# A change to a kernel

A Trainium2 kernel in raw Bass. Each change is traced through the code before it is run; then its result is given, and at the end why.

## The inputs

The reference program's inputs, by name, type and shape:

~~~text
x: float32 [128, 64, 512]
adj: float32 [64, 64]
L0_gnn_bias: float32 [512]
L1_gnn_W_lang: float32 [512, 512]
L1_gnn_W_grav: float32 [512, 512]
L1_gnn_W_V: float32 [512, 512]
L1_gnn_W_O: float32 [512, 512]
L1_gnn_gate_logit: float32 []
L1_gnn_log_sigma: float32 []
~~~

## The kernel

This version passes the check below. Parts that the changes do not touch are left out, as marked.

~~~python
import concourse.bass as bass
from concourse import mybir
from contextlib import ExitStack
def bass_two_layer_graph_resnorm(
    nc: bass.Bass,
    x: bass.AP,
    adj: bass.AP,
    bias: bass.AP,
    w_lang: bass.AP,
    w_grav: bass.AP,
    w_v: bass.AP,
    w_o: bass.AP,
    gate_logit: bass.AP,
    log_sigma: bass.AP,
    out: bass.AP,
):
    fp32 = mybir.dt.float32
    fp32r = mybir.dt.float32r
    ALU = mybir.AluOpType
    ACT = mybir.ActivationFunctionType
    ROW = mybir.AxisListType.X
    B, N, D = x.shape
    R = 128
    NP = 4
    NG = B * N // (R * NP)
    DC = D // R
    GT = NP * R
    LN_EPS = 1e-5
    EPS = 1e-8
    L, G = 0, 1
    NBLK = DC * (DC + 1) // 2
    ROW_AT = [i * DC - i * (i - 1) // 2 for i in range(DC)]
    PROJ = [(L, 3), (L, 0), (L, 2), (L, 1), (G, 3), (G, 0), (G, 2), (G, 1)] + [("u", t) for t in range(NP)]
    NPROJ = len(PROJ)
    WARM_UP = 27
    NRING = 3
    NSETUP = 2 * DC + 2 * DC
    def ring_of(k):
        return (NSETUP + k) % NRING
    x_v = x.rearrange("(g a t) n f -> g a n t f", a=2, t=NP)
    out_v = out.rearrange("(g a h c) n f -> g a h (c n) f", a=2, h=2, c=2)
    ctx = ExitStack()
    with ctx:
        def sb(name, shape, dt=fp32):
            return ctx.enter_context(nc.sbuf_tensor(name, shape, dt))
        def pb(name):
            return ctx.enter_context(nc.psum_tensor(name, [R, 512], fp32))
        def sem(name):
            return ctx.enter_context(nc.semaphore(name))
        def half(i):
            return slice(i * N, (i + 1) * N)
        ident = sb("ident", [R, R])
        ident_c = sb("ident_c", [R, N])
        off_diag = sb("off_diag", [R, N])
        adj_c = sb("adj_c", [R, N])
        mask = sb("mask", [R, N])
        mix = sb("mix", [R, N])
        bias_bc = sb("bias_bc", [R, D])
        gates = sb("gates", [R, 2])
        gate_e = sb("gate_e", [R, 2])
# ... lines 61 to 67 left out
        M_lo = sb("M_lo", [R, DC, D], fp32r)
        x_sb = [sb(f"x_sb{i}", [R, NP, D]) for i in range(2)]
        h_sb = [sb(f"h_sb{i}", [R, NP, D]) for i in range(3)]
        hT_hi = [sb(f"hT_hi{i}", [R, DC, GT], fp32r) for i in range(2)]
        hT_lo = [sb(f"hT_lo{i}", [R, DC, GT], fp32r) for i in range(2)]
        hT = [sb(f"hT{i}", [R, DC, GT]) for i in range(2)]
        yT = sb("yT", [R, DC, 2, GT])
        u_sb = sb("u_sb", [R, NP, D])
        P_sb = sb("P_sb", [R, 2, 2, 2, N])
        diag_scr = sb("diag_scr", [R, 2 * 2 * 2, N])
# ... lines 78 to 81 left out
        X = sb("X", [R, 2, NP, N])
        XW = sb("XW", [R, 2, NP, N])
        K_sb = sb("K_sb", [R, NP, N])
        KT = sb("KT", [R, 2, R])
# ... lines 86 to 111 left out
        ring = [pb(f"ring{i}") for i in range(NRING)]
        bank_y = [pb(f"bank_y{a}") for a in range(2)]
        bank_z = [pb(f"bank_z{a}") for a in range(2)]
        bank_s = pb("bank_s")
# ... lines 116 to 137 left out
        y_added = sem("y_added")
# ... lines 139 to 148 left out
        proj_done = sem("proj_done")
        proj_out = sem("proj_out")
        gram_done = sem("gram_done")
        p_copied = sem("p_copied")
# ... lines 153 to 158 left out
        inv_ready = sem("inv_ready")
# ... lines 160 to 162 left out
        s2_done = sem("s2_done")
        x0_done = sem("x0_done")
        xl_done = sem("xl_done")
        exp_done = sem("exp_done")
# ... lines 167 to 173 left out
        kt_done = sem("kt_done")
        kt_copied = sem("kt_copied")
        ku_done = sem("ku_done")
        z_added = sem("z_added")
        z_counted = sem("z_counted")
        z_stats = sem("z_stats")
# ... lines 180 to 182 left out
        o_ready = sem("o_ready")
        o_last_ready = sem("o_last_ready")
        stored = [sem(f"stored{p}") for p in range(NP)]
        block = ctx.enter_context(nc.Block())
        def parts(hi, lo, hi2, lo2):
            return [(hi, hi2), (hi, lo2), (lo, hi2)]
        def settle(engine):
            engine.nop(nofuse=True)
        @block.sync
        def _(sp):
            def load_x(g, done, t=slice(0, NP)):
                for a in range(2):
                    sp.dma_start(x_sb[g % 2][half(a), t, :], x_v[g][a][:, t, :]).then_inc(done, 16)
            def load_w(i, w):
                sp.dma_start(w_raw[i], w.rearrange("(c p) d -> p c d", p=R)).then_inc(w_loaded[i], 16)
            load_x(0, x0_loaded[0], slice(0, 2))
            for c in range(2):
                sp.dma_start(adj_c[half(c), :], adj).then_inc(adj_loaded, 16)
            load_w(0, w_lang)
            sp.dma_start(bias_bc[:, :], bias.partition_broadcast(R)).then_inc(bias_loaded, 16)
            load_x(0, x0_loaded[1], slice(2, 4))
            sp.dma_start(gates[:, 0:1], gate_logit.partition_broadcast(R)).then_inc(gates_loaded, 16)
            sp.dma_start(gates[:, 1:2], log_sigma.partition_broadcast(R)).then_inc(gates_loaded, 16)
            load_w(1, w_grav)
            load_w(3, w_o)
            load_w(2, w_v)
            load_x(1, x_loaded[1])
            def load(g):
                sp.wait_ge(l0_done, NP * g - NP)
                load_x(g, x_loaded[g % 2])
            def store(g):
                for p in range(NP):
                    if g == NG - 1 and p == NP - 1:
                        sp.wait_ge(o_last_ready, 1)
                    else:
                        sp.wait_ge(o_ready, NP * g + p + 1)
                    sp.dma_start(out_v[g][p % 2][p // 2], h_sb[g % 3][:, p, :]).then_inc(stored[p], 16)
            load(2)
            load(3)
            for g in range(NG):
                if g + 4 < NG:
                    load(g + 4)
                store(g)
            for p in range(NP):
                sp.wait_ge(stored[p], 16 * NG)
        @block.tensor
        def _(pe):
            def layer0(g, h):
                if g == 0:
                    pe.wait_ge(x0_loaded[h], 32)
                else:
                    pe.wait_ge(x_loaded[g % 2], 32 * ((g + 1) // 2))
                if h:
                    pe.wait_ge(y_added, NP * g + 2)
                elif g > 0:
                    pe.wait_ge(hT_split, NP * g - 2)
                    pe.wait_ge(hT_copied, NP * g - 2)
                    if g > 1:
                        pe.wait_ge(x0_done, g - 1)
                for c in range(2):
                    for a in range(2):
                        last = pe.matmul(bank_y[a][half(c), :], mix[half(a), :], x_sb[g % 2][half(a), 2 * h + c, :],
                                         start=True, stop=True, tile_position=(a * N, c * N))
                last.then_inc(l0_done, 2)
            def transpose_h(g, p):
                pe.wait_ge(h_ready, NP * g + p + 1)
                if p < 2:
                    pe.wait_ge(y_added, NP * g + NP)
                elif g > 1:
                    pe.wait_ge(z_added, NP * g - NP)
                elif g == 1:
                    pe.wait_ge(hT_split, p + 1)
                    pe.wait_ge(hT_copied, p + 1)
                for i in range(DC):
                    s = slice(i * R, (i + 1) * R)
                    last = pe.transpose(hT_bank[p][:, s], h_sb[g % 3][:, p, s], ident[:, :])
                last.then_inc(hT_done, 1)
            def project(g, k):
                kind, j = PROJ[k]
                par = g % 2
                if k == 0:
                    pe.wait_ge(hT_split, NP * g + NP)
                if g == 0 and k < NRING:
                    pe.wait_ge(setup_split, NSETUP - NRING + 1 + k)
                else:
                    pe.wait_ge(proj_out, NPROJ * g + k - NRING + 1)
                if kind == "u":
                    s = slice(j * R, (j + 1) * R)
                    terms = [(a[:, i, s], b[:, i, :]) for i in range(DC)
                             for a, b in parts(hT_hi[par], hT_lo[par], M_hi, M_lo)]
                else:
                    terms = [(a[:, ROW_AT[i] + j - i, :], b[:, i, :]) for i in range(j + 1)
                             for a, b in parts(T_hi[kind], T_lo[kind], hT_hi[par], hT_lo[par])]
                for n, (a, b) in enumerate(terms):
                    last = pe.matmul(ring[ring_of(k)][:, :], a, b, start=n == 0, stop=n == len(terms) - 1)
                last.then_inc(proj_done, 1)
            def gram(g):
                pe.wait_ge(proj_out, NPROJ * g + 2 * DC)
                pe.wait_ge(hT_copied, NP * g + NP)
                if g > 0:
                    pe.wait_ge(kt_copied, g)
                for h in range(2):
                    for a in range(2):
                        for i in range(DC):
                            for c in range(2):
                                t = slice((4 * h + 2 * c + a) * N, (4 * h + 2 * c + a + 1) * N)
                                last = pe.matmul(p_ps[half(c), h, :, a, :], hT[g % 2][:, i, t], yT[:, i, :, t],
                                                 start=i == 0, stop=i == DC - 1, tile_position=(0, c * N))
                last.then_inc(gram_done, 1)
            def transpose_p(g):
                pe.wait_ge(p_copied, g + 1)
                pe.wait_ge(shift_done, g + 1)
                for h in range(2):
                    for s in (L, G):
                        last = pe.transpose(pt_ps[:, h, s, :], P_sb[:, h, s, :, :].rearrange("r a j -> r (a j)"),
                                            ident[:, :])
                last.then_inc(pt_done, 1)
            def rows(g):
                pe.wait_ge(inv_ready, g + 1)
                if g < NG - 1:
                    pe.wait_ge(hT_split, NP * g + NP + 1)
                    pe.wait_ge(hT_copied, NP * g + NP + 1)
                for h in range(2):
                    last = pe.transpose(row_ps[:, h, :], inv_rep[:, 2 * h:2 * h + 2, :].rearrange("r a j -> r (a j)"),
                                        ident[:, :])
                last.then_inc(rows_done, 1)
            def transpose_k(g):
                pe.wait_ge(k_done, g + 1)
                for h in range(2):
                    last = pe.transpose(kt_ps[:, h, :], K_sb[:, 2 * h:2 * h + 2, :].rearrange("r a j -> r (a j)"),
                                        ident[:, :])
                last.then_inc(kt_done, 1)
            def apply_k(g, h):
                pe.wait_ge(kt_copied, g + 1)
                pe.wait_ge(proj_out, NPROJ * g + 2 * DC + 2 * h + 2)
                if h:
                    pe.wait_ge(z_added, NP * g + 2)
                elif g < NG - 1:
                    pe.wait_ge(hT_split, NP * g + 2 * NP)
                    pe.wait_ge(hT_copied, NP * g + 2 * NP)
                else:
                    pe.wait_ge(z_added, NP * g)
                for c in range(2):
                    for a in range(2):
                        last = pe.matmul(bank_z[a][half(c), :], KT[half(a), h, half(c)], u_sb[half(a), 2 * h + c, :],
                                         start=True, stop=True, tile_position=(a * N, c * N))
                last.then_inc(ku_done, 2)
            def step(g, tail=True):
                project(g, 0)
                project(g, 1)
                project(g, 2)
                if tail:
                    transpose_k(g - 1)
                layer0(g + 1, 0)
                if tail:
                    apply_k(g - 1, 0)
                project(g, 3)
                project(g, 4)
                project(g, 5)
                layer0(g + 1, 1)
                if tail:
                    apply_k(g - 1, 1)
                project(g, 6)
                transpose_h(g + 1, 0)
                project(g, 7)
                project(g, 8)
                gram(g)
                transpose_h(g + 1, 1)
                project(g, 9)
                transpose_h(g + 1, 2)
                transpose_p(g)
                transpose_h(g + 1, 3)
                project(g, 10)
                project(g, 11)
                rows(g)
            at = 0
            def setup(cols, terms, split_by=None, split_before=0):
                nonlocal at
                if at >= NRING:
                    pe.wait_ge(setup_split, at - NRING + 1)
                for n, (a, b) in enumerate(terms):
                    if split_by is not None and n % 3 == 0:
                        pe.wait_ge(split_by, split_before + n // 3 + 1)
                    last = pe.matmul(ring[at % NRING][:, 0:cols], a, b, start=n == 0, stop=n == len(terms) - 1)
                last.then_inc(setup_done, 1)
                at += 1
            pe.wait_ge(ident_ready, 2)
            for _ in range(WARM_UP):
                pe.transpose(bank_s[:, 0:R], ident[:, :], ident[:, :])
            pe.wait_ge(mix_steps, 4)
            for s in (L, G):
                layer0(0, s)
                for i in range(DC):
                    setup(D - i * R, [(a[:, e, i * R:(i + 1) * R], b[:, e, i * R:D]) for e in range(DC)
                                      for a, b in parts(W_hi[s], W_lo[s], W_hi[s], W_lo[s])],
                          w_lo_done if i == 0 else None, DC * s)
            pe.wait_ge(w_loaded[3], 16)
            for e in range(DC):
                if e == NRING:
                    transpose_h(0, 0)
                pe.wait_ge(setup_split, at - NRING + 1)
                for f in range(DC):
                    last = pe.transpose(ring[at % NRING][:, f * R:(f + 1) * R],
                                        w_raw[3][:, f, e * R:(e + 1) * R], ident[:, :])
                last.then_inc(setup_done, 1)
# ... lines 388 to 391 left out
            for i in range(DC):
                setup(D, [(a[:, e, i * R:(i + 1) * R], b[:, e, :]) for e in range(DC)
                          for a, b in parts(W_hi[2], W_lo[2], W_hi[3], W_lo[3])],
                      setup_split if i == 0 else None, 2 * DC)
            step(0, tail=False)
            for g in range(1, NG - 1):
                step(g)
            g = NG - 1
            project(g, 0)
            project(g, 1)
            project(g, 2)
            transpose_k(g - 1)
            project(g, 3)
            project(g, 4)
            project(g, 5)
            project(g, 6)
            project(g, 7)
            apply_k(g - 1, 0)
            gram(g)
            apply_k(g - 1, 1)
            project(g, 8)
            transpose_p(g)
            project(g, 9)
            rows(g)
            project(g, 10)
            project(g, 11)
            transpose_k(g)
            apply_k(g, 0)
            apply_k(g, 1)
        @block.scalar
        def _(act):
            def copy(dst, src, scale=1.0):
                return act.activation(dst, src, ACT.Copy, scale=scale)
            def hT_view(t, p):
                return t[:, :, :].rearrange("f i (t a n) -> f i t a n", a=2, n=N)[:, :, p // 2 * 2:p // 2 * 2 + 2,
                                                                                 p % 2, :]
            def normalise_h(g, p):
                act.wait_ge(y_scale, 2 * g + p // 2 + 1)
                act.activation(h_sb[g % 3][:, p, :], h_sb[g % 3][:, p, :], ACT.Identity, scale=y_rs[:, p:p + 1],
                               bias=y_nb[:, p:p + 1]).then_inc(h_ready, 1)
            def hi_hT(g, p):
                act.wait_ge(hT_done, NP * g + p + 1)
                copy(hT_view(hT_hi[g % 2], p),
                     hT_bank[p][:, :].rearrange("f (i c n) -> f i c n", i=DC, c=2)).then_inc(hT_hi_done, 1)
            def copy_hT(g, p):
                act.wait_ge(hT_done, NP * g + p + 1)
                copy(hT_view(hT[g % 2], p),
                     hT_bank[p][:, :].rearrange("f (i c n) -> f i c n", i=DC, c=2)).then_inc(hT_copied, 1)
            def evict(g, k):
                kind, j = PROJ[k]
                act.wait_ge(proj_done, NPROJ * g + k + 1)
                dst = u_sb[:, j, :] if kind == "u" else yT[:, j, kind, :]
                copy(dst, ring[ring_of(k)][:, :]).then_inc(proj_out, 1)
            def copy_p(g):
                act.wait_ge(gram_done, g + 1)
                if g > 0:
                    act.wait_ge(s2_done, g)
                copy(P_sb[:, :, :, :, :].rearrange("r h s a j -> r (h s a j)"), bank_s[:, :]).then_inc(p_copied, 1)
            def exp_g(g):
                act.wait_ge(s2_done, g + 1)
                act.activation(E_g[:, :, :, :], S2[:, :, G, :, :], ACT.Exp, scale=inv_2s2[:, 0:1]).then_inc(exp_done, 1)
            def copy_kt(g):
                act.wait_ge(kt_done, g + 1)
                copy(KT[:, :, :], kt_ps).then_inc(kt_copied, 1)
            def normalise_out(g, p):
                act.wait_ge(z_scale, 2 * g + p // 2 + 1)
                act.activation(h_sb[g % 3][:, p, :], h_sb[g % 3][:, p, :], ACT.Identity, scale=z_rs[:, p:p + 1],
                               bias=z_nb[:, p:p + 1]).then_inc(o_ready, 1)
            def step(g, tail=True):
                evict(g, 0)
                evict(g, 1)
                if tail:
                    copy_kt(g - 1)
                evict(g, 2)
                evict(g, 3)
                evict(g, 4)
                normalise_h(g + 1, 0)
                evict(g, 5)
                normalise_h(g + 1, 1)
                hi_hT(g + 1, 0)
                evict(g, 6)
                copy_hT(g + 1, 0)
                evict(g, 7)
                evict(g, 8)
                if tail:
                    normalise_out(g - 1, 0)
                    normalise_out(g - 1, 1)
                normalise_h(g + 1, 2)
                normalise_h(g + 1, 3)
                copy_p(g)
                copy_hT(g + 1, 1)
                hi_hT(g + 1, 1)
                evict(g, 9)
                if tail:
                    normalise_out(g - 1, 2)
                copy_hT(g + 1, 2)
                hi_hT(g + 1, 2)
                hi_hT(g + 1, 3)
                evict(g, 10)
                copy_hT(g + 1, 3)
                evict(g, 11)
                if tail:
                    normalise_out(g - 1, 3)
                exp_g(g)
            def hi_weight(i):
                act.wait_ge(w_loaded[i], 16)
                for c in range(DC):
                    copy(W_hi[i][:, c, :], w_raw[i][:, c, :]).then_inc(w_hi_done, 1)
            def hi_row(s, i):
                at = DC * s + i
                act.wait_ge(setup_done, at + 1)
                bank = ring[at % NRING]
                last = copy(T_hi[s][:, ROW_AT[i], :], bank[:, 0:R])
                if i < DC - 1:
                    last = copy(T_hi[s][:, ROW_AT[i] + 1:ROW_AT[i] + DC - i, :],
                                bank[:, R:D - i * R].rearrange("p (b c) -> p b c", c=R), scale=2.0)
                last.then_inc(setup_hi, 1)
            def hi_value(dst, at):
                for i in range(DC):
                    act.wait_ge(setup_done, at + i + 1)
                    copy(dst[:, i, :], ring[(at + i) % NRING][:, :]).then_inc(setup_hi, 1)
            hi_weight(0)
            act.wait_ge(gates_loaded, 32)
# ... lines 515 to 518 left out
            for i in range(1, DC):
                hi_row(L, i)
            normalise_h(0, 0)
            normalise_h(0, 1)
            hi_weight(2)
            for i in range(DC):
                hi_row(G, i)
                if i >= 2:
                    normalise_h(0, i)
            hi_value(W_hi[3], 2 * DC)
            for p in range(NP):
                copy_hT(0, p)
                hi_hT(0, p)
            hi_value(M_hi, 3 * DC)
            step(0, tail=False)
            for g in range(1, NG - 1):
                step(g)
            g = NG - 1
            evict(g, 0)
            copy_kt(g - 1)
            evict(g, 1)
            evict(g, 2)
            evict(g, 3)
            evict(g, 4)
            evict(g, 5)
            evict(g, 6)
            evict(g, 7)
            copy_p(g)
            normalise_out(g - 1, 0)
            evict(g, 8)
            evict(g, 9)
            exp_g(g)
            copy_kt(g)
            normalise_out(g - 1, 1)
            evict(g, 10)
            evict(g, 11)
            normalise_out(g - 1, 2)
            normalise_out(g - 1, 3)
            normalise_out(g, 0)
            normalise_out(g, 1)
            normalise_out(g, 2)
        @block.vector
        def _(dve):
            def hT_view(t, p):
                return t[:, :, :].rearrange("f i (t a n) -> f i t a n", a=2, n=N)[:, :, p // 2 * 2:p // 2 * 2 + 2,
                                                                                 p % 2, :]
            def add_y(g, p):
                dve.wait_ge(l0_done, NP * g + p // 2 * 2 + 2)
                if g > 2:
                    dve.wait_ge(stored[p], 16 * g - 32)
                dve.tensor_tensor(h_sb[g % 3][:, p, :], bank_y[p % 2][:, :], bias_bc[:, :],
                                  ALU.add).then_inc(y_added, 1)
            def count_y(g, h):
                for p in (2 * h, 2 * h + 1):
                    dve.wait_ge(y_added, NP * g + p + 1)
                    dve.bn_stats(y_bn[:, p, :], h_sb[g % 3][:, p, :]).then_inc(y_counted, 1)
                dve.wait_ge(y_counted, NP * g + 2 * h + 2)
                settle(dve)
                for p in (2 * h, 2 * h + 1):
                    last = dve.bn_aggr(y_mv[:, p, :], y_bn[:, p, :])
                last.then_inc(y_stats, 1)
            def lo_hT(g, p):
                dve.wait_ge(hT_hi_done, NP * g + p + 1)
                dve.wait_ge(hT_copied, NP * g + p + 1)
                dve.tensor_tensor(hT_view(hT_lo[g % 2], p), hT_view(hT[g % 2], p), hT_view(hT_hi[g % 2], p),
                                  ALU.subtract).then_inc(hT_split, 1)
            def diagonals(g):
                dve.wait_ge(p_copied, g + 1)
                dve.tensor_tensor(diag_scr[:, :, :], P_sb[:, :, :, :, :].rearrange("r h s a j -> r (h s a) j"),
                                  ident_c[:, :].unsqueeze(1).broadcast_to([R, 8, N]), ALU.mult).then_inc(diag_done, 1)
                dve.wait_ge(diag_done, g + 1)
                if g > 0:
                    dve.wait_ge(floors_ready, g)
                dve.tensor_reduce(sq[:, :, :, :].rearrange("r h s a -> r (h s a)"), diag_scr[:, :, :], ROW,
                                  ALU.add).then_inc(sq_done, 1)
            def shift(g):
                dve.wait_ge(sq_done, g + 1)
                settle(dve)
                dve.tensor_tensor(P_sb[:, :, G, :, :], P_sb[:, :, G, :, :],
                                  sq[:, :, G, :].unsqueeze(3).broadcast_to([R, 2, 2, N]),
                                  ALU.subtract).then_inc(shift_done, 1)
            def add_p(g):
                dve.wait_ge(pt_done, g + 1)
                for c in range(2):
                    for a in range(2):
                        last = dve.tensor_tensor(S2[half(c), :, :, a, :], pt_ps[half(a), :, :, half(c)],
                                                 P_sb[half(c), :, :, a, :], ALU.add)
                last.then_inc(s2_done, 1)
            def weigh(g):
                dve.wait_ge(rows_done, g + 1)
                dve.wait_ge(s2_done, g + 1)
                for c in range(2):
                    for a in range(2):
                        last = dve.scalar_tensor_tensor(X0[half(c), :, a, :], S2[half(c), :, L, a, :], 0.0,
                                                        row_ps[half(a), :, half(c)], ALU.max, ALU.mult)
                last.then_inc(x0_done, 1)
                dve.wait_ge(x0_done, g + 1)
                dve.tensor_tensor(X[:, L, :, :], X0[:, :, :, :].rearrange("r h a j -> r (h a) j"),
                                  mask[:, :].unsqueeze(1).broadcast_to([R, NP, N]), ALU.mult).then_inc(xl_done, 1)
            def coefficients(g):
                dve.wait_ge(exp_done, g + 1)
                dve.scalar_tensor_tensor(X[:, G, :, :], E_g[:, :, :, :].rearrange("r h a j -> r (h a) j"), 1.0,
                                         mask[:, :].unsqueeze(1).broadcast_to([R, NP, N]), ALU.min,
                                         ALU.mult).then_inc(xg_done, 1)
                dve.wait_ge(xg_done, g + 1)
                dve.wait_ge(xl_done, g + 1)
                dve.tensor_reduce(sums[:, :, :].rearrange("r s p -> r (s p)"),
                                  X[:, :, :, :].rearrange("r s p j -> r (s p) j"), ROW, ALU.add).then_inc(sums_done, 1)
                dve.wait_ge(sums_done, g + 1)
                dve.wait_ge(floors_ready, g + 1)
                settle(dve)
                dve.tensor_tensor(dens[:, :, :], sums[:, :, :], floors[:, :, :], ALU.max).then_inc(dens_done, 1)
                dve.wait_ge(dens_done, g + 1)
                dve.reciprocal(recs[:, :, :], dens[:, :, :]).then_inc(recs_done, 1)
                dve.wait_ge(recs_done, g + 1)
                dve.tensor_tensor(coef[:, :, :], recs[:, :, :], mixw[:, :, :], ALU.mult).then_inc(coef_done, 1)
            def combine(g):
                dve.wait_ge(coef_done, g + 1)
                settle(dve)
                dve.tensor_tensor(XW[:, :, :, :].rearrange("r s p j -> r (s p) j"),
                                  X[:, :, :, :].rearrange("r s p j -> r (s p) j"),
                                  coef[:, :, :].rearrange("r s p -> r (s p)").unsqueeze(2).broadcast_to([R, 8, N]),
                                  ALU.mult).then_inc(xw_done, 1)
                dve.wait_ge(xw_done, g + 1)
                if g > 0:
                    dve.wait_ge(kt_done, g)
                dve.tensor_tensor(K_sb[:, :, :], XW[:, L, :, :], XW[:, G, :, :], ALU.add).then_inc(k_done, 1)
            def add_z(g, p):
                dve.wait_ge(ku_done, NP * g + p // 2 * 2 + 2)
                dve.tensor_tensor(h_sb[g % 3][:, p, :], bank_z[p % 2][:, :], h_sb[g % 3][:, p, :],
                                  ALU.add).then_inc(z_added, 1)
            def count_z(g, p):
                dve.wait_ge(z_added, NP * g + p + 1)
                dve.bn_stats(z_bn[:, p, :], h_sb[g % 3][:, p, :]).then_inc(z_counted, 1)
            def gather_z(g, h):
                dve.wait_ge(z_counted, NP * g + 2 * h + 2)
                if g > 0:
                    dve.wait_ge(z_scale, 2 * g - 1 + h)
                settle(dve)
                for p in (2 * h, 2 * h + 1):
                    last = dve.bn_aggr(z_mv[:, p, :], z_bn[:, p, :])
                last.then_inc(z_stats, 1)
            def step(g, tail=True):
                add_y(g + 1, 0)
                add_y(g + 1, 1)
                if tail:
                    add_z(g - 1, 0)
                count_y(g + 1, 0)
                if tail:
                    count_z(g - 1, 0)
                    add_z(g - 1, 1)
                add_y(g + 1, 2)
                if tail:
                    add_z(g - 1, 2)
                add_y(g + 1, 3)
                if tail:
                    count_z(g - 1, 1)
                    gather_z(g - 1, 0)
                    count_z(g - 1, 2)
                count_y(g + 1, 1)
                if tail:
                    add_z(g - 1, 3)
                    count_z(g - 1, 3)
                diagonals(g)
                lo_hT(g + 1, 0)
                shift(g)
                if tail:
                    gather_z(g - 1, 1)
                lo_hT(g + 1, 1)
                add_p(g)
                lo_hT(g + 1, 2)
                lo_hT(g + 1, 3)
                weigh(g)
                coefficients(g)
                combine(g)
# ... lines 694 to 697 left out
            dve.wait_ge(adj_loaded, 32)
            dve.tensor_tensor(mix[:, :], adj_c[:, :], adj_c[:, :], ALU.mult).then_inc(mix_steps, 1)
            dve.wait_ge(mix_steps, 3)
            dve.tensor_tensor(mix[:, :], mix[:, :], ident_c[:, :], ALU.add).then_inc(mix_steps, 1)
            dve.tensor_tensor(mask[:, :], adj_c[:, :], off_diag[:, :], ALU.mult).then_inc(mix_steps, 1)
            def lo_weight(i, first, end):
                at = (0, 1, 2)[i]
                for c in range(first, end):
                    dve.wait_ge(w_hi_done, DC * at + c + 1)
                    dve.tensor_tensor(W_lo[i][:, c, :], w_raw[i][:, c, :], W_hi[i][:, c, :],
                                      ALU.subtract).then_inc(w_lo_done, 1)
            def lo_row(s, i):
                at = DC * s + i
                dve.wait_ge(setup_hi, at + 1)
                bank = ring[at % NRING]
                first = ROW_AT[i]
                last = dve.tensor_tensor(T_lo[s][:, first, :], bank[:, 0:R], T_hi[s][:, first, :], ALU.subtract)
                if i < DC - 1:
                    b = slice(first + 1, first + DC - i)
                    last = dve.scalar_tensor_tensor(
                        T_lo[s][:, b, :], bank[:, R:D - i * R].rearrange("p (b c) -> p b c", c=R), 2.0,
                        T_hi[s][:, b, :], ALU.mult, ALU.subtract)
                last.then_inc(setup_split, 1)
            def lo_value(hi, lo, at):
                for i in range(DC):
                    dve.wait_ge(setup_hi, at + i + 1)
                    dve.tensor_tensor(lo[:, i, :], ring[(at + i) % NRING][:, :], hi[:, i, :],
                                      ALU.subtract).then_inc(setup_split, 1)
            lo_weight(0, 0, DC)
            dve.wait_ge(bias_loaded, 16)
            add_y(0, 0)
            add_y(0, 1)
            lo_row(L, 0)
            count_y(0, 0)
            lo_weight(1, 0, 2)
            lo_row(L, 1)
# ... lines 734 to 747 left out
            dve.wait_ge(gate_steps, 3)
            add_y(0, 2)
            add_y(0, 3)
            count_y(0, 1)
            for i in range(DC):
                lo_row(G, i)
# ... lines 754 to 757 left out
            lo_value(M_hi, M_lo, 3 * DC)
            step(0, tail=False)
            for g in range(1, NG - 1):
                step(g)
            g = NG - 1
            add_z(g - 1, 0)
            add_z(g - 1, 1)
            diagonals(g)
            shift(g)
            count_z(g - 1, 0)
            count_z(g - 1, 1)
            gather_z(g - 1, 0)
            add_z(g - 1, 2)
            add_p(g)
            weigh(g)
            coefficients(g)
            combine(g)
            add_z(g - 1, 3)
            count_z(g - 1, 2)
            count_z(g - 1, 3)
            gather_z(g - 1, 1)
            add_z(g, 0)
            add_z(g, 1)
            count_z(g, 0)
            count_z(g, 1)
            add_z(g, 2)
            gather_z(g, 0)
            count_z(g, 2)
            add_z(g, 3)
            count_z(g, 3)
            gather_z(g, 1)
            dve.wait_ge(z_scale, 2 * g + 2)
            settle(dve)
            last_rows = h_sb[g % 3][:, NP - 1, :]
            dve.tensor_scalar(last_rows, last_rows, z_rs[:, NP - 1:NP], z_nb[:, NP - 1:NP], ALU.mult,
                              ALU.add).then_inc(o_last_ready, 1)
        @block.gpsimd
        def _(pool):
            def scale_of(stats, ve_done, rs_done, scale, mv, ve, nm, rs, nb, d, h):
                pq = slice(2 * h, 2 * h + 2)
                pool.wait_ge(stats, d + 1)
                settle(pool)
                pool.tensor_scalar(ve[:, pq], mv[:, pq, 1], LN_EPS, None, ALU.add).then_inc(ve_done, 1)
                pool.wait_ge(ve_done, d + 1)
                pool.tensor_tensor(rs[:, pq], ve[:, pq], pow_neg_half[:, 0:2], ALU.pow).then_inc(rs_done, 1)
                pool.tensor_scalar(nm[:, pq], mv[:, pq, 0], -1.0, None, ALU.mult).then_inc(rs_done, 1)
                pool.wait_ge(rs_done, 2 * d + 2)
                pool.tensor_tensor(nb[:, pq], nm[:, pq], rs[:, pq], ALU.mult).then_inc(scale, 1)
            def scale_y(g, h):
                scale_of(y_stats, y_ve_done, y_rs_done, y_scale, y_mv, y_ve, y_nm, y_rs, y_nb, 2 * g + h, h)
            def scale_z(g, h):
                if g > 0:
                    pool.wait_ge(o_ready, NP * g - NP + 2 * h + 2)
                scale_of(z_stats, z_ve_done, z_rs_done, z_scale, z_mv, z_ve, z_nm, z_rs, z_nb, 2 * g + h, h)
            def columns(g):
                pool.wait_ge(sq_done, g + 1)
                settle(pool)
                pool.tensor_scalar(sq_floor[:, :].rearrange("r (h a) -> r h a", a=2), sq[:, :, L, :], EPS * EPS, None,
                                   ALU.max).then_inc(floor_done, 1)
                pool.wait_ge(floor_done, g + 1)
                pool.tensor_tensor(inv_norm[:, :], sq_floor[:, :], pow_neg_half[:, :], ALU.pow).then_inc(inv_done, 1)
                pool.tensor_scalar(sq_eps[:, :], sq_floor[:, :], 2 * EPS, None, ALU.mult).then_inc(sq_eps_done, 1)
                pool.wait_ge(inv_done, g + 1)
                pool.tensor_copy(inv_rep[:, :, :], inv_norm[:, :].unsqueeze(2).broadcast_to([R, NP, N])).then_inc(
                    inv_ready, 1)
                pool.wait_ge(sq_eps_done, g + 1)
                pool.tensor_tensor(floors[:, L, :], sq_eps[:, :], inv_norm[:, :], ALU.mult).then_inc(floors_ready, 1)
            def step(g, tail=True):
                scale_y(g + 1, 0)
                if tail:
                    scale_z(g - 1, 0)
                scale_y(g + 1, 1)
                if tail:
                    scale_z(g - 1, 1)
                columns(g)
            pool.memset(ident[:, :], 0.0).then_inc(ident_ready, 1)
            pool.wait_ge(ident_ready, 1)
            pool.affine_select(out=ident[:, :], in_=ident[:, :], compare_op=ALU.not_equal, fill=1.0, base=0,
                               pattern=[[-1, R]], channel_multiplier=1).then_inc(ident_ready, 1)
            pool.memset(pow_neg_half[:, :], -0.5)
            pool.memset(floors[:, G, :], EPS).then_inc(pow_ready, 1)
            pool.wait_ge(pow_ready, 1)
            for h in range(2):
                scale_y(0, h)
            step(0, tail=False)
            for g in range(1, NG - 1):
                step(g)
            g = NG - 1
            columns(g)
            scale_z(g - 1, 0)
            scale_z(g - 1, 1)
            scale_z(g, 0)
            scale_z(g, 1)
_INS = ['x', 'adj', 'L0_gnn_bias', 'L1_gnn_W_lang', 'L1_gnn_W_grav', 'L1_gnn_W_V', 'L1_gnn_W_O', 'L1_gnn_gate_logit',
        'L1_gnn_log_sigma']
_OUTS = [((128, 64, 512), 'float32')]
def kernel(**inputs):
# ... lines 855 to 860 left out
    for name in _INS:
        a = _np.ascontiguousarray(inputs[name])
        arrays[f"in_{name}_dram"] = a
        args.append(nc.dram_tensor(f"in_{name}_dram", a.shape, _mybir.dt.from_np(a.dtype), kind="ExternalInput").ap())
    for i, (shape, dtype) in enumerate(_OUTS):
        dt = _mybir.dt.from_np(_np.dtype(dtype))
        args.append(nc.dram_tensor(f"out_{i}_dram", shape, dt, kind="ExternalOutput").ap())
# ... lines 868 to 872 left out
~~~

## The check

Each version is built for the chip and then run in the instruction-level simulator with its race detector on. The run must end, and the outputs must be finite and agree with the reference within bounds. A version can fail by a data race, a semaphore race, a deadlock, NaN or inf, wrong values, a read of memory that it has not written, or a refusal by the build. The simulator fills memory that was never written with NaN and refuses most reads of bytes that still belong to an earlier tile.

## Change 1, to the kernel above

~~~diff
--- before.py
+++ after.py
@@ -35,8 +35,13 @@
     WARM_UP = 27
     NRING = 3
     NSETUP = 2 * DC + 2 * DC
-    def ring_of(k):
-        return (NSETUP + k) % NRING
+    AT_Y = 6
+    def place(g, k):
+        return (NPROJ + 1) * g + k + (g < NG - 1 and k >= AT_Y)
+    def ring_of(g, k):
+        return (NSETUP + place(g, k)) % NRING
+    def ring_of_y(g):
+        return (NSETUP + (NPROJ + 1) * (g - 1) + AT_Y) % NRING
     x_v = x.rearrange("(g a t) n f -> g a n t f", a=2, t=NP)
     out_v = out.rearrange("(g a h c) n f -> g a h (c n) f", a=2, h=2, c=2)
     ctx = ExitStack()
@@ -186,6 +191,14 @@
         block = ctx.enter_context(nc.Block())
         def parts(hi, lo, hi2, lo2):
             return [(hi, hi2), (hi, lo2), (lo, hi2)]
+        def y_bank(g, p):
+            if p < 2:
+                return bank_y[p]
+            if g == 0:
+                return bank_z[p - 2]
+            return bank_s if p == 2 else ring[ring_of_y(g)]
+        def z_bank(p):
+            return bank_z[p] if p < 2 else bank_y[p - 2]
         def settle(engine):
             engine.nop(nofuse=True)
         @block.sync
@@ -227,13 +240,23 @@
                 sp.wait_ge(stored[p], 16 * NG)
         @block.tensor
         def _(pe):
+            def ring_free(n):
+                g = min((n - NRING) // (NPROJ + 1), NG - 1)
+                k = n - NRING - (NPROJ + 1) * g
+                if g < NG - 1 and k == AT_Y:
+                    pe.wait_ge(y_added, NP * g + 2 * NP)
+                else:
+                    pe.wait_ge(proj_out, NPROJ * g + k - (g < NG - 1 and k > AT_Y) + 1)
             def layer0(g, h):
                 if g == 0:
                     pe.wait_ge(x0_loaded[h], 32)
                 else:
                     pe.wait_ge(x_loaded[g % 2], 32 * ((g + 1) // 2))
                 if h:
-                    pe.wait_ge(y_added, NP * g + 2)
+                    if g > 1:
+                        pe.wait_ge(kt_copied, g - 1)
+                    if g > 0:
+                        ring_free((NPROJ + 1) * (g - 1) + AT_Y)
                 elif g > 0:
                     pe.wait_ge(hT_split, NP * g - 2)
                     pe.wait_ge(hT_copied, NP * g - 2)
@@ -241,16 +264,14 @@
                         pe.wait_ge(x0_done, g - 1)
                 for c in range(2):
                     for a in range(2):
-                        last = pe.matmul(bank_y[a][half(c), :], mix[half(a), :], x_sb[g % 2][half(a), 2 * h + c, :],
+                        last = pe.matmul(y_bank(g, 2 * h + a)[half(c), :], mix[half(a), :], x_sb[g % 2][half(a), 2 * h + c, :],
                                          start=True, stop=True, tile_position=(a * N, c * N))
                 last.then_inc(l0_done, 2)
             def transpose_h(g, p):
                 pe.wait_ge(h_ready, NP * g + p + 1)
-                if p < 2:
-                    pe.wait_ge(y_added, NP * g + NP)
-                elif g > 1:
-                    pe.wait_ge(z_added, NP * g - NP)
-                elif g == 1:
+                if g > 1:
+                    pe.wait_ge(z_added, NP * g - 2 * NP + (2 if p > 1 else NP))
+                elif g == 1 and p > 1:
                     pe.wait_ge(hT_split, p + 1)
                     pe.wait_ge(hT_copied, p + 1)
                 for i in range(DC):
@@ -265,7 +286,7 @@
                 if g == 0 and k < NRING:
                     pe.wait_ge(setup_split, NSETUP - NRING + 1 + k)
                 else:
-                    pe.wait_ge(proj_out, NPROJ * g + k - NRING + 1)
+                    ring_free(place(g, k))
                 if kind == "u":
                     s = slice(j * R, (j + 1) * R)
                     terms = [(a[:, i, s], b[:, i, :]) for i in range(DC)
@@ -274,13 +295,15 @@
                     terms = [(a[:, ROW_AT[i] + j - i, :], b[:, i, :]) for i in range(j + 1)
                              for a, b in parts(T_hi[kind], T_lo[kind], hT_hi[par], hT_lo[par])]
                 for n, (a, b) in enumerate(terms):
-                    last = pe.matmul(ring[ring_of(k)][:, :], a, b, start=n == 0, stop=n == len(terms) - 1)
+                    last = pe.matmul(ring[ring_of(g, k)][:, :], a, b, start=n == 0, stop=n == len(terms) - 1)
                 last.then_inc(proj_done, 1)
             def gram(g):
                 pe.wait_ge(proj_out, NPROJ * g + 2 * DC)
                 pe.wait_ge(hT_copied, NP * g + NP)
                 if g > 0:
                     pe.wait_ge(kt_copied, g)
+                if g < NG - 1:
+                    pe.wait_ge(y_added, NP * g + NP + 3)
                 for h in range(2):
                     for a in range(2):
                         for i in range(DC):
@@ -315,46 +338,49 @@
             def apply_k(g, h):
                 pe.wait_ge(kt_copied, g + 1)
                 pe.wait_ge(proj_out, NPROJ * g + 2 * DC + 2 * h + 2)
-                if h:
-                    pe.wait_ge(z_added, NP * g + 2)
-                elif g < NG - 1:
+                if g == NG - 1:
+                    pe.wait_ge(z_added, NP * g)
+                    pe.wait_ge(x0_done, g + 1)
+                elif h and g < NG - 2:
+                    pe.wait_ge(y_added, NP * g + 2 * NP + 2)
+                else:
                     pe.wait_ge(hT_split, NP * g + 2 * NP)
                     pe.wait_ge(hT_copied, NP * g + 2 * NP)
-                else:
-                    pe.wait_ge(z_added, NP * g)
+                    if h:
+                        pe.wait_ge(x0_done, g + 1)
                 for c in range(2):
                     for a in range(2):
-                        last = pe.matmul(bank_z[a][half(c), :], KT[half(a), h, half(c)], u_sb[half(a), 2 * h + c, :],
+                        last = pe.matmul(z_bank(2 * h + a)[half(c), :], KT[half(a), h, half(c)], u_sb[half(a), 2 * h + c, :],
                                          start=True, stop=True, tile_position=(a * N, c * N))
                 last.then_inc(ku_done, 2)
             def step(g, tail=True):
                 project(g, 0)
                 project(g, 1)
+                if tail:
+                    transpose_k(g - 1)
                 project(g, 2)
-                if tail:
-                    transpose_k(g - 1)
+                project(g, 3)
                 layer0(g + 1, 0)
                 if tail:
                     apply_k(g - 1, 0)
-                project(g, 3)
                 project(g, 4)
                 project(g, 5)
                 layer0(g + 1, 1)
                 if tail:
                     apply_k(g - 1, 1)
                 project(g, 6)
-                transpose_h(g + 1, 0)
                 project(g, 7)
                 project(g, 8)
                 gram(g)
+                transpose_h(g + 1, 0)
                 transpose_h(g + 1, 1)
                 project(g, 9)
+                transpose_p(g)
                 transpose_h(g + 1, 2)
-                transpose_p(g)
                 transpose_h(g + 1, 3)
                 project(g, 10)
+                rows(g)
                 project(g, 11)
-                rows(g)
             at = 0
             def setup(cols, terms, split_by=None, split_before=0):
                 nonlocal at
@@ -399,8 +425,8 @@
             g = NG - 1
             project(g, 0)
             project(g, 1)
+            transpose_k(g - 1)
             project(g, 2)
-            transpose_k(g - 1)
             project(g, 3)
             project(g, 4)
             project(g, 5)
@@ -410,8 +436,8 @@
             gram(g)
             apply_k(g - 1, 1)
             project(g, 8)
+            project(g, 9)
             transpose_p(g)
-            project(g, 9)
             rows(g)
             project(g, 10)
             project(g, 11)
@@ -441,7 +467,7 @@
                 kind, j = PROJ[k]
                 act.wait_ge(proj_done, NPROJ * g + k + 1)
                 dst = u_sb[:, j, :] if kind == "u" else yT[:, j, kind, :]
-                copy(dst, ring[ring_of(k)][:, :]).then_inc(proj_out, 1)
+                copy(dst, ring[ring_of(g, k)][:, :]).then_inc(proj_out, 1)
             def copy_p(g):
                 act.wait_ge(gram_done, g + 1)
                 if g > 0:
@@ -465,34 +491,34 @@
                 evict(g, 2)
                 evict(g, 3)
                 evict(g, 4)
+                evict(g, 5)
                 normalise_h(g + 1, 0)
-                evict(g, 5)
                 normalise_h(g + 1, 1)
-                hi_hT(g + 1, 0)
+                if tail:
+                    normalise_out(g - 1, 0)
                 evict(g, 6)
-                copy_hT(g + 1, 0)
                 evict(g, 7)
-                evict(g, 8)
-                if tail:
-                    normalise_out(g - 1, 0)
-                    normalise_out(g - 1, 1)
                 normalise_h(g + 1, 2)
                 normalise_h(g + 1, 3)
+                evict(g, 8)
+                if tail:
+                    normalise_out(g - 1, 1)
                 copy_p(g)
+                copy_hT(g + 1, 0)
+                hi_hT(g + 1, 0)
                 copy_hT(g + 1, 1)
                 hi_hT(g + 1, 1)
                 evict(g, 9)
-                if tail:
-                    normalise_out(g - 1, 2)
                 copy_hT(g + 1, 2)
                 hi_hT(g + 1, 2)
+                exp_g(g)
+                copy_hT(g + 1, 3)
                 hi_hT(g + 1, 3)
                 evict(g, 10)
-                copy_hT(g + 1, 3)
+                if tail:
+                    normalise_out(g - 1, 2)
+                    normalise_out(g - 1, 3)
                 evict(g, 11)
-                if tail:
-                    normalise_out(g - 1, 3)
-                exp_g(g)
             def hi_weight(i):
                 act.wait_ge(w_loaded[i], 16)
                 for c in range(DC):
@@ -535,8 +561,8 @@
                 step(g)
             g = NG - 1
             evict(g, 0)
+            evict(g, 1)
             copy_kt(g - 1)
-            evict(g, 1)
             evict(g, 2)
             evict(g, 3)
             evict(g, 4)
@@ -544,14 +570,14 @@
             evict(g, 6)
             evict(g, 7)
             copy_p(g)
+            evict(g, 8)
             normalise_out(g - 1, 0)
-            evict(g, 8)
+            normalise_out(g - 1, 1)
             evict(g, 9)
             exp_g(g)
-            copy_kt(g)
-            normalise_out(g - 1, 1)
             evict(g, 10)
             evict(g, 11)
+            copy_kt(g)
             normalise_out(g - 1, 2)
             normalise_out(g - 1, 3)
             normalise_out(g, 0)
@@ -566,7 +592,7 @@
                 dve.wait_ge(l0_done, NP * g + p // 2 * 2 + 2)
                 if g > 2:
                     dve.wait_ge(stored[p], 16 * g - 32)
-                dve.tensor_tensor(h_sb[g % 3][:, p, :], bank_y[p % 2][:, :], bias_bc[:, :],
+                dve.tensor_tensor(h_sb[g % 3][:, p, :], y_bank(g, p)[:, :], bias_bc[:, :],
                                   ALU.add).then_inc(y_added, 1)
             def count_y(g, h):
                 for p in (2 * h, 2 * h + 1):
@@ -645,7 +671,7 @@
                 dve.tensor_tensor(K_sb[:, :, :], XW[:, L, :, :], XW[:, G, :, :], ALU.add).then_inc(k_done, 1)
             def add_z(g, p):
                 dve.wait_ge(ku_done, NP * g + p // 2 * 2 + 2)
-                dve.tensor_tensor(h_sb[g % 3][:, p, :], bank_z[p % 2][:, :], h_sb[g % 3][:, p, :],
+                dve.tensor_tensor(h_sb[g % 3][:, p, :], z_bank(p)[:, :], h_sb[g % 3][:, p, :],
                                   ALU.add).then_inc(z_added, 1)
             def count_z(g, p):
                 dve.wait_ge(z_added, NP * g + p + 1)
@@ -663,27 +689,24 @@
                 add_y(g + 1, 1)
                 if tail:
                     add_z(g - 1, 0)
+                    add_z(g - 1, 1)
                 count_y(g + 1, 0)
+                add_y(g + 1, 2)
+                add_y(g + 1, 3)
+                if tail:
+                    add_z(g - 1, 2)
+                    add_z(g - 1, 3)
+                count_y(g + 1, 1)
                 if tail:
                     count_z(g - 1, 0)
-                    add_z(g - 1, 1)
-                add_y(g + 1, 2)
-                if tail:
-                    add_z(g - 1, 2)
-                add_y(g + 1, 3)
-                if tail:
                     count_z(g - 1, 1)
                     gather_z(g - 1, 0)
                     count_z(g - 1, 2)
-                count_y(g + 1, 1)
-                if tail:
-                    add_z(g - 1, 3)
                     count_z(g - 1, 3)
+                    gather_z(g - 1, 1)
                 diagonals(g)
+                shift(g)
                 lo_hT(g + 1, 0)
-                shift(g)
-                if tail:
-                    gather_z(g - 1, 1)
                 lo_hT(g + 1, 1)
                 add_p(g)
                 lo_hT(g + 1, 2)
@@ -764,15 +787,15 @@
             add_z(g - 1, 1)
             diagonals(g)
             shift(g)
+            add_z(g - 1, 2)
+            add_z(g - 1, 3)
             count_z(g - 1, 0)
             count_z(g - 1, 1)
             gather_z(g - 1, 0)
-            add_z(g - 1, 2)
             add_p(g)
             weigh(g)
             coefficients(g)
             combine(g)
-            add_z(g - 1, 3)
             count_z(g - 1, 2)
             count_z(g - 1, 3)
             gather_z(g - 1, 1)
@@ -780,10 +803,10 @@
             add_z(g, 1)
             count_z(g, 0)
             count_z(g, 1)
+            gather_z(g, 0)
             add_z(g, 2)
-            gather_z(g, 0)
+            add_z(g, 3)
             count_z(g, 2)
-            add_z(g, 3)
             count_z(g, 3)
             gather_z(g, 1)
             dve.wait_ge(z_scale, 2 * g + 2)
@@ -824,10 +847,9 @@
                 pool.tensor_tensor(floors[:, L, :], sq_eps[:, :], inv_norm[:, :], ALU.mult).then_inc(floors_ready, 1)
             def step(g, tail=True):
                 scale_y(g + 1, 0)
+                scale_y(g + 1, 1)
                 if tail:
                     scale_z(g - 1, 0)
-                scale_y(g + 1, 1)
-                if tail:
                     scale_z(g - 1, 1)
                 columns(g)
             pool.memset(ident[:, :], 0.0).then_inc(ident_ready, 1)
~~~

### Trace

**1.** The diff, in order:
- `place`, `ring_of`, `ring_of_y`: ring numbering becomes 13 places per group, one of them for a y tile.
- `y_bank`, `z_bank`: y(g,2) moves to `bank_s` and y(g,3) to a ring bank (g=0: `bank_z`). z(g,2) and z(g,3) move to `bank_y[0]` and `bank_y[1]`.
- `ring_free`: waits on `proj_out` or `y_added`.
- `layer0`, `transpose_h`, `project`, `gram`, `apply_k`: new banks and waits.
- PE `step` and the PE tail: reordered.
- ACT: `evict` index, `step` and tail reordered.
- DVE: `add_y` and `add_z` banks, `step` and tail reordered.
- Pool: `scale_y(g + 1, 1)` before `scale_z`.

**2.** Constants. x is 128×64×512, so NG=16, DC=4, NSETUP=16 and NPROJ=12. PSUM holds 3+2+2+1=8 banks, unchanged. The views `hT_bank`, `p_ps`, `pt_ps`, `kt_ps` and `row_ps` are defined in lines left out. The diff has no hunk there, so they keep their places.

**3.** Does the ring numbering agree with its waits?
- In step g, y(g+1,3) has place 13g+6; projections 6..11 have places 13g+7..13g+12.
- g=0, k=3: n=3, n-3=0, wait `proj_out` ≥ 1, evict(0,0). Right.
- `layer0(1,1)`: n=6, wait `proj_out` ≥ 4, evict(0,3), place 3. Right.
- `project(0,8)`: place 9, n-3=6, wait `y_added` ≥ 8, which is y(1,3). Right.
- `project(0,9)`: place 10, predecessor 7, wait 7-1+1=7, evict(0,6). Right.
- Middle, g=7, k=0: place 91, predecessor 88 = group 6, k=10, wait 72+10=82, evict(6,9). Right.
- g=15, k=0: place 195, predecessor 192 = group 14, k=10, wait 178, evict(14,9). Right. k=11: predecessor 203, k=8, wait 189, evict(15,8). Right.

PE, ACT and DVE use the same formula. The ring closes.

**4.** Is `bank_s` free for y(g+1,2)? `layer0(g+1,1)` waits `kt_copied` ≥ g, so KT(g-1) has been copied; that follows `k_done`, hence `add_p(g-1)`. For g=0 only the warm-up precedes. `gram(g)` then waits `y_added` ≥ 4g+7, exactly y(g+1,2). Closed both ways.

**5.** `bank_z`. y(0,2) and y(0,3) live there. `transpose_h(0,2)` waits `h_ready` 3, which goes through `y_scale` 2 and `y_stats` to `y_added` 4. Later, `apply_k(g,0)` waits `hT_split` and `hT_copied` ≥ 4g+8, and `transpose_h(g,2)` waits `z_added` ≥ 4g-6, which is z(g-2,1). Closed.

**6.** `bank_y` in steady steps. `apply_k(g-1,1)` writes z(g-1,2) and z(g-1,3) after `y_added` ≥ 4g+6, so y(g+1,0) and y(g+1,1) are read. `transpose_h(g+1,0)` waits `z_added` ≥ 4g, all of z(g-1). Then `rows(g)` waits `hT_split` ≥ 4g+5. So in a steady step `rows(g)` inherits the release of z(g-1,2) and z(g-1,3) through the hT transpose. `layer0(g+2,0)` waits `x0_done` ≥ g+1.

**7.** Where does `row_ps` live? Its definition is left out, but printed waits fix the bank. `rows` waits for only the first tile of hT(g+1), the content of `hT_bank[0]`. In the kernel before the change, `transpose_h` for p<2 waited on `y_added` and `layer0(.,0)` waits on `x0_done`, the reader of `row_ps`. The new `apply_k` adds `x0_done` before z tiles 2 and 3 go to `bank_y`. All point to `row_ps` in the `bank_y` pair, at `hT_bank[0]`.

**8.** Deadlock in the steady orders? `project(g,8)` needs add_y(g+1,3). DVE ahead of that has only add_y 0,1, add_z(g-1,0..1) and count_y(g+1,0), fed by `layer0(g+1,0)` and `apply_k(g-1,0)`, both earlier on PE. ACT's `normalise_out(g-1,0)` before evict 6 needs gather_z(g-1,0), which needs `apply_k(g-1,1)`, issued before `project(g,6)`. Pool's `scale_z(g-1,0)` needs `o_ready` from group g-2 only. `exp_g` needs `transpose_p(g)`, which precedes `transpose_h(g+1,2)`. No cycle appears.

**9.** SBUF reuse. `u_sb` tile 0 is evicted after `project(g,8)`, later on PE than `apply_k(g-1,0)`. The Trainium skill states that matmuls start and complete in program order, so this holds. KT is overwritten only after a later `transpose_k`. Closed.

**10.** The PE tail, g=15: `apply_k(g - 1, 1)`, `project(g, 8)`, `project(g, 9)`, `transpose_p(g)`, `rows(g)`. `apply_k(14,1)` waits `hT_split` ≥ 64 and `x0_done` ≥ 15, so its writes to `bank_y` are safe. It raises `ku_done` to 60, after which z(14,2) and z(14,3) sit there until DVE reads them.

What does `rows(15)` wait for? `pe.wait_ge(inv_ready, g + 1)` gives 16. The `hT_split` wait is under `if g < NG - 1` and is skipped. No transpose_h(16,0) exists to carry the `z_added` wait of step 6. The tail DVE order is add_z(14,0), add_z(14,1), `diagonals(15)`, `shift(15)`, then `add_z(g - 1, 2)`, `add_z(g - 1, 3)`.

**11.** Does another wait order these reads before `rows(15)`?
- `inv_ready` 16 comes from Pool `columns(15)`, which waits `sq_done` 16, raised in `diagonals(15)` before add_z(14,2). Pool runs `columns` ahead of `scale_z(14,0)`.
- `transpose_p(15)` waits `p_copied` 16 and `shift_done` 16, both before add_z(14,2).
- `project(15,8)` and `project(15,9)` wait for evict(15,5) and evict(15,6), which ACT issues before any `normalise_out(14,.)`.
- `gram(15)` is earlier on PE and waits only `proj_out`, `hT_copied` and `kt_copied`.
- The wait `z_added` ≥ 60 stands first in `apply_k(15,0)`, after `rows(15)`.

Nothing closes it. The PE transpose into `row_ps` can overwrite or meet DVE's read of a z(14) tile in the same `bank_y` bank. The Trainium skill says a TensorE write and a VectorE read in one bank and quadrant at once is a PSUM collision. Before the change z used `bank_z`, so this pair did not exist.

**12.** Rest of the tail. `apply_k(15,0)` and `apply_k(15,1)` wait `z_added` ≥ 60 and `x0_done` ≥ 16, so the last z tiles do not overwrite unread rows. DVE's later gathers need `scale_z(14,.)`, whose `o_ready` requirements are met by earlier groups. No hang is found.

**13.** Weighing. Ring, `bank_s`, `bank_z` and steady `bank_y` all close. The one open place is the last group's `rows(15)` against add_z(14,2), or add_z(14,3) if `row_ps` is in the other bank of the pair. The placement of `row_ps` is inferred from the waits. The forecast is a data race on a `bank_y` bank, with wrong values in group 14 only a secondary possibility.

Verdict before the run: it fails with a data race (chance of passing: 10 in 100).

### Result

The version failed with a data race.

~~~text
PsumBankConflict: PSUM bank conflict (core 0): PE WRITE(bank_y0) and the earlier DVE READ(bank_y0) both use PSUM bank 3, partitions 0-31, and nothing orders them: the earlier instruction is DVE instruction #760 and engine PE is only synchronized with DVE instructions through #759.
Prior Instruction I-6795 : DVE TensorTensor wait:S[ku_done]>=60 out=[dt.float32@h_sb2_set+1024:[[2048, 128], [1, 512]]] in=[dt.float32@bank_y0_set:[[512, 128], [1, 512]], dt.float32@h_sb2_set+1024:[[2048, 128], [1, 512]]] op=AluOpType.add  update:S[z_added]++1
Current Instruction I-4000 :  PE Matmult wait:S[inv_ready]>=16 out=[dt.float32@bank_y0_set:[[512, 128], [1, 128]]] in=[dt.float32@ident_set:[[128, 128], [1, 128]], dt.float32@inv_rep_set:[[256, 128], [1, 128]]] start_tensor_calc=True stop_tensor_calc=True is_transpose=True tile_size=(128, 128) tile_position=(0, 0) 
~~~

## Trying a fix

Steps 10 and 11 found it. PE's wait `inv_ready` >= 16 is `rows(15)`; DVE #760, waiting `ku_done` >= 60, is `add_z(14,2)` reading `bank_y0`. `rows(15)` needs `z_added` >= 59, that read's own increment, before it writes; only this last call lacks the hT waits.

~~~diff
--- before.py
+++ after.py
@@ -326,4 +326,6 @@
                     pe.wait_ge(hT_split, NP * g + NP + 1)
                     pe.wait_ge(hT_copied, NP * g + NP + 1)
+                else:
+                    pe.wait_ge(z_added, NP * g - 1)
                 for h in range(2):
                     last = pe.transpose(row_ps[:, h, :], inv_rep[:, 2 * h:2 * h + 2, :].rearrange("r a j -> r (a j)"),
~~~

Count 59 is reached exactly when `add_z(14,2)` completes, so its read of `bank_y0` precedes the transposes. No cycle appears: `apply_k(14,1)` is earlier on PE, and on DVE the add stands before `add_p(15)` and `weigh(15)`, needing neither `pt_done` nor `rows_done` of group 15. The steady steps keep their chain through `transpose_h`. The remaining risk is a second conflict hidden by the first, perhaps through a left-out view; the printed waits suggest none. Chance of passing: 90 in 100.

The patched version passed the check.

The run confirms that the patched version passes the check, race detector included; it was not run on a chip. The patch cures the fault: `rows(15)` now follows `add_z(14,2)`, whose completion brings `z_added` to 59. It gives up the possible overlap of that read with `rows(15)`, and PE work queued behind it waits too. Change 1 otherwise stays whole, and the printed code shows no other place to mend.

## Why change 1 failed

The rule that decides the case is stated in the message and in the Trainium skill's PSUM page: a TensorE write and a VectorE access to one bank and quadrant must be ordered, by a direct wait or by a chain of waits. Before the change `add_z` read `bank_z`, so the last `rows` call shared no bank with it and needed no such order.

The skill says the chip does not arbitrate and that colliding reads return wrong data, so a chip is exposed; whether its timing overlaps here was not run.

The trace in hindsight. Steps 10 and 11 decided it. The bank of `row_ps` in step 7 was inferred because its definition is left out; the message confirms `bank_y0`, so the doubt about add_z(14,3) in step 13 falls away for the reported pair.

Step 8 is false in "DVE ahead of that has only add_y 0,1, add_z(g-1,0..1) and count_y(g+1,0)": `add_y(g + 1, 2)` also stands ahead of `add_y(g + 1, 3)`, and both need `layer0(g+1,1)`. That call is issued before `project(g,6)`, so the finding of no cycle survives. The patched version's completed run agrees with it.

To carry over. When tiles move to a PSUM bank shared with another writer, check the last group separately. A release inherited from the next group's transpose is missing there, and the reader may stand later on its engine than the instruction whose semaphore the writer waits for.
